# A change to a kernel

A Trainium2 kernel in raw Bass. Each change is traced through the code before it is run; then its result is given, and at the end why.

## The inputs

From the reference program:

~~~python
kernel_name = 'mk_gnn_preln_d4_gnn_r64_a08bd0'
~~~

The reference program's inputs, by name, type and shape:

~~~text
x: float32 [50000, 128]
src: int32 [12500]
dst: int32 [12500]
L0_gnn_W: float32 [128, 128]
L0_gnn_source_scorer: float32 [8, 1, 16]
L0_gnn_target_scorer: float32 [8, 1, 16]
L1_gnn_ctx: float32 [1, 64]
L1_gnn_W1: float32 [128, 128]
L1_gnn_b1: float32 [128]
L1_gnn_W2: float32 [128, 128]
L1_gnn_b2: float32 [128]
L1_gnn_Wg: float32 [64, 128]
L1_gnn_bg: float32 [128]
L1_gnn_Wb: float32 [64, 128]
L2_gnn_W_msg1: float32 [256, 128]
L2_gnn_b_msg1: float32 [128]
L2_gnn_W_msg2: float32 [128, 128]
L2_gnn_b_msg2: float32 [128]
L2_gnn_W_upd1: float32 [256, 128]
L2_gnn_b_upd1: float32 [128]
L2_gnn_W_upd2: float32 [128, 128]
L2_gnn_b_upd2: float32 [128]
L3_gnn_W1: float32 [128, 256]
L3_gnn_b1: float32 [256]
L3_gnn_W2: float32 [256, 128]
L3_gnn_b2: float32 [128]
~~~

## The kernel

This version passes the check below. Parts that the changes do not touch are left out, as marked.

~~~python
import concourse.bass as bass
from concourse import mybir
from contextlib import ExitStack, contextmanager
from collections import namedtuple
def gnn_four_layers(nc, T, out):
    f32, i32, bf16 = mybir.dt.float32, mybir.dt.int32, mybir.dt.bfloat16
    ALU = mybir.AluOpType
    ACT = mybir.ActivationFunctionType
    AX = mybir.AxisListType
    x_in, src_in, dst_in = T["x"], T["src"], T["dst"]
    N, D = x_in.shape
    E = src_in.shape[0]
    H, F = T["L0_gnn_source_scorer"].shape[0], T["L0_gnn_source_scorer"].shape[2]
    P = 125
    TG = 4
    GR = P * TG
    NT, NG = E // P, E // GR
    ND = N // GR
    J = N // H
    NJ = J // P
    GPN = D // F
    GW = D + 2 * H
    FW = H + D
    MW = D + H + 1
# ... lines 25 to 31 left out
    slot_of = dram("slot_of", (N, 1), i32)
# ... lines 33 to 50 left out
    def move(eng, tile, view, sem, store=False):
        for a, z in CUTS:
            if store:
                eng.dma_start(view[a:z], tile[a:z]).then_inc(sem, 16)
            else:
                eng.dma_start(tile[a:z], view[a:z]).then_inc(sem, 16)
    def gather(gp, dst, table, index, limit, sem):
        gp.indirect_dma_start(dst, None, table, bass.IndirectOffsetOnAxis(index, 0), bounds_check=limit,
                              oob_is_err=False).then_inc(sem, 16)
    top = ExitStack()
    with top:
        def sb(name, shape, dt=f32, ctx=top):
            return ctx.enter_context(nc.sbuf_tensor(name, shape, dt))
# ... lines 64 to 76 left out
        w_feat = sb("w_feat", [128, H, GW])
# ... lines 78 to 96 left out
        idx = sb("idx", [128, 6, NT], i32)
        SRC, DST, LAST, SLOT, SRC_SLOT, DST_SLOT = range(6)
# ... lines 99 to 105 left out
        psum = top.enter_context(nc.psum_tensor("psum", [128, 8, 512], f32))
        with phase() as ctx:
# ... lines 108 to 146 left out
            def _(sp):
# ... lines 148 to 189 left out
                sp.dma_start(slot_of.rearrange("(p c) a -> p (c a)", p=P), blank[0:P, :]).then_inc(s_mst, 16)
                sp.wait_ge(s_mst, 16)
            @blk.gpsimd
            def _(gp):
# ... lines 194 to 204 left out
                gp.iota(idx[0:P, SLOT, :], pattern=[[P, NT]], base=0, channel_multiplier=1).then_inc(s_slot, 1)
                gp.wait_ge(s_v, 3 * H + 3)
# ... lines 207 to 212 left out
                def step(ins):
                    steps[0] += 1
                    ins.then_inc(s_v, 1)
                    v.wait_ge(s_v, steps[0])
# ... lines 217 to 263 left out
            def _(pe):
                pe.wait_ge(s_v, 3 * H + 10)
# ... lines 266 to 268 left out
            def _(act):
                act.wait_ge(s_v, 3 * H + 11)
                act.activation(gate[:, :], bg_bc[:, :], ACT.Sigmoid).then_inc(s_sig, 1)
        C = 20
# ... lines 273 to 277 left out
        def start(eng, s, *dma):
            for one in s:
                eng.sem_inc(one, C)
            for many in dma:
                for one in many:
                    eng.sem_inc(one, DONE)
        def before(k):
            return DONE * k + DONE
        def landed(k):
            return DONE * k + 2 * DONE
        def count_one(gp, dst, table, sem):
            gather(gp, dst, table, nowhere[0:P, :], table.shape[0] - 1, sem)
        SL = 5
        SI = NG // SL
        assert NG % SL == 0 and ND % SL == 0
        def in_order(eng, turn, groups=NG):
# ... lines 294 to 314 stand in the diff
        def reused(n):
            return n - SL + 1 + C
        def ln_stats(v, x, ln, s, k):
            for t in range(TG):
                last = v.bn_stats(ln.st[0:P, t, :], x[0:P, t, :])
            last.then_inc(s.st, 1)
            v.wait_ge(s.st, k + 1 + C)
            v.sem_inc(s.hold, 1)
            for t in range(TG):
                last = v.bn_aggr(ln.mv[0:P, t, :], ln.st[0:P, t, :])
            last.then_inc(s.mv, 1)
            v.wait_ge(s.mv, k + 1 + C)
            v.tensor_scalar(ln.var[0:P, :], ln.mv[0:P, :, 1], EPS, None, ALU.add).then_inc(s.var, 1)
        def ln_power(gp, ln, s, k):
            gp.wait_ge(s.var, k + 1 + C)
            gp.sem_inc(s.order, 1)
            gp.tensor_tensor(ln.rstd[0:P, :], ln.var[0:P, :], neghalf[0:P, :], ALU.pow).then_inc(s.rstd, 1)
        def ln_apply(v, x, ln, scale, xn, done):
            for t in range(TG):
                last = v.tensor_scalar(xn[0:P, t, :], x[0:P, t, :], ln.mv[0:P, t, 0:1], scale[0:P, t:t + 1],
                                       ALU.subtract, ALU.mult)
            last.then_inc(done, 1)
        TV = TG // 2
        def ln_apply_first(v, x, ln, xn, done, shifted):
            v.scalar_tensor_tensor(ln.shift[0:P, TV:TG], ln.mv[0:P, TV:TG, 0], -1.0, ln.rstd[0:P, TV:TG],
                                   ALU.mult, ALU.mult).then_inc(shifted, 1)
            for t in range(TV):
                last = v.tensor_scalar(xn[0:P, t, :], x[0:P, t, :], ln.mv[0:P, t, 0:1], ln.rstd[0:P, t:t + 1],
                                       ALU.subtract, ALU.mult)
            last.then_inc(done, 1)
        def ln_apply_rest(act, x, ln, xn, done):
            for t in range(TV, TG):
                last = act.activation(xn[0:P, t, :], x[0:P, t, :], ACT.Identity, bias=ln.shift[0:P, t:t + 1],
                                      scale=ln.rstd[0:P, t:t + 1])
            last.then_inc(done, 1)
        def ln_buffers(ctx, name, n):
# ... lines 351 to 353 left out
            rstd = sb(f"{name}_rstd", [128, n, TG], ctx=ctx)
            shift = sb(f"{name}_shift", [128, n, TG], ctx=ctx)
            Norm = namedtuple("Norm", "st mv var rstd shift")
            return [Norm(st[:, b], mv[:, b], var[:, b], rstd[:, b], shift[:, b]) for b in range(n)]
        def transposes(pe, ps, x):
            for t in range(TG):
                last = pe.transpose(ps[:, t * P:(t + 1) * P], x[0:P, t, :], ident[0:P, 0:P])
            return last
        def rows_times(pe, ps, cols, w, start=True, stop=True):
            for t in range(TG):
                last = pe.matmul(ps[0:P, t * D:(t + 1) * D], cols[:, t * P:(t + 1) * P], w, start=start,
                                 stop=start or (stop and t == TG - 1))
            return last
        def bias_rows(pe, ps, which):
            pe.matmul(ps[0:P, :], ones3[:, 0:P], bias_parts[:, which, :], start=True, stop=False)
        def flat(x):
            return x.rearrange("p t d -> p (t d)")
        def bank(b):
# ... lines 372 to 379 stand in the diff
            hT = sb("f_hT", [128, L, GR], ctx=ctx)
# ... lines 381 to 387 stand in the diff
            d_tgt = dma_counters(ctx, "f_targets_stored", 2)
            d_map, d_xs, d_xst = sem("f_map_written", ctx), sem("f_xsrc_gathered", ctx), sem("f_xsrc_stored", ctx)
            xv = x_in.rearrange("(h j) d -> j h d", h=H)
            tabv = feat_tab.rearrange("(j g) c -> j g c", g=GPN)
            tgtv = tgt_tab.rearrange("(j g) h -> j g h", g=GPN)
            xsv = slots(xsrc_d)
# ... lines 394 to 400 stand in the diff
                        move(sp, xr[:, b], xv[bass.ds((2 * i + j) * P, P), 4 * q:4 * q + 4, :], d_x[b])
# ... lines 402 to 488 stand in the diff
                K = 3
                LAYERS = 2 if taps else 3
                KU = 2 if taps else 4
                R = 5
                NI = groups // L
                TASKS, PRODUCTS = K * L, LAYERS * L
                assert groups % L == 0 and PRODUCTS % R == 0 and PRODUCTS % 2 == 0 and L >= 5
                res = sb(prefix + "_res", [128, L, TG, D], ctx=ctx)
                ln = ln_buffers(ctx, prefix, L)
                xn = sb(prefix + "_xn", [128, L, TG, D], ctx=ctx)
                hT = sb(prefix + "_hT", [128, 2, GR], ctx=ctx)
                uT = sb(prefix + "_uT", [128, R, 2, GR], ctx=ctx)
                hid = sb(prefix + "_hid", [128, L, TG, D], ctx=ctx) if taps else None
                if map_reads:
                    cur = sb(prefix + "_cur", [128, L, 2, TG], i32, ctx=ctx)
                    got = sb(prefix + "_got", [128, L, 2, TG], i32, ctx=ctx)
                    d_got = dma_counters(ctx, prefix + "_slots_read", L)
                s = counters(ctx, prefix, "st mv var rstd order shift xn xa tr hT u uT leaky rows res htr hid cur got")
# ... lines 507 to 522 left out
                def _(sp):
                    with sp.Fori(0, NI) as i:
                        for b in range(L):
                            if taps:
                                sp.wait_ge(s.xn, norm_of(i, b - L) + 1 + C)
                                sp.wait_ge(s.xa, norm_of(i, b - L) + 1 + C)
                            else:
                                sp.wait_ge(d_out[b], before(i))
                            move(sp, res[:, b], src[L * i + b], d_x[b])
                        if taps:
                            for t in range(TASKS + 4):
                                if t < TASKS:
                                    sp.wait_ge(s.xn, norm_of(i, t) + 1 + C)
# ... lines 536 to 541 left out
                    for b in range(L):
                        if taps:
                            sp.wait_ge(d_xn[b], before(K * NI))
                            sp.wait_ge(d_hid[b], before(NI))
                        else:
                            sp.wait_ge(d_out[b], before(NI))
                @blk.vector
                def _(v):
                    start(v, s, d_x, d_out, d_xn, d_hid)
                    with v.Fori(0, NI) as i:
                        for t in range(-1, PRODUCTS + 3):
# ... lines 553 to 560 left out
                            if t + 1 < TASKS:
                                q = t + 1
                                v.wait_ge(s.rstd, norm_of(i, q) + 1 + C)
                                if taps:
                                    v.wait_ge(d_xn[q % L], before(K * i + q // L))
# ... lines 566 to 574 left out
                        for q in range(PRODUCTS + 4, TASKS):
                            v.wait_ge(s.rstd, norm_of(i, q) + 1 + C)
                            v.wait_ge(d_xn[q % L], before(K * i + q // L))
                            ln_apply_first(v, res[:, q % L], ln[q % L], xn[:, q % L], s.xn, s.shift)
                @blk.gpsimd
                def _(gp):
                    with gp.Fori(0, NI) as i:
                        for t in range(TASKS):
# ... lines 583 to 587 left out
                            if t < L:
                                gp.tensor_copy(cur[0:P, b], idx[0:P, SRC:DST + 1, bass.ds(TG * n, TG)]).then_inc(s.cur, 1)
                                gp.wait_ge(s.cur, n + 1 + C)
                                gp.sem_inc(s.order, 1)
# ... lines 592 to 601 left out
                def _(pe):
# ... lines 603 to 605 left out
                    with pe.Fori(0, NI) as i:
                        for t in range(PRODUCTS + 2):
# ... lines 608 to 619 left out
                            if t >= 2:
# ... lines 621 to 625 left out
                                ps = bank(4 + r % 2)
                                bias_rows(pe, ps, BIAS[k])
                                for half, w in enumerate(W_ROW[k]):
                                    last = rows_times(pe, ps, uT[:, r % R, half], w, start=False,
                                                      stop=half == len(W_ROW[k]) - 1)
                                last.then_inc(s.rows, 1)
                                if taps and k == 0:
                                    pe.wait_ge(s.hid, L * i + r - 1 + C)
                                    for c in range(TG):
                                        last = pe.transpose(bank(6 + r % 2)[0:P, c * D:(c + 1) * D],
# ... lines 636 to 669 left out
        LAYERS = range(3)
        CHAIN = 2 * len(LAYERS)
        def node_chain(ctx, prefix, first, groups, banks):
            xin = sb(prefix + "_xin", [128, SL, TG, D], ctx=ctx)
            res = sb(prefix + "_res", [128, SL, TG, D], ctx=ctx)
            xn = sb(prefix + "_xn", [128, len(LAYERS), TG, D], ctx=ctx)
            hT = sb(prefix + "_hT", [128, len(LAYERS), GR], ctx=ctx)
# ... lines 677 to 686 left out
            TR, COL, ROW = banks
# ... lines 688 to 735 left out
            def products(pe, late):
# ... lines 737 to 747 left out
                for k in LAYERS:
                    for i, b, n in late(2 * k + 1):
# ... lines 750 to 754 left out
                        for half, w in enumerate(W_ROW[k]):
                            last = rows_times(pe, bank(ROW[k]), uT[:, k + half], w, start=False,
                                              stop=half == len(W_ROW[k]) - 1)
                        last.then_inc(s[k].rows, 1)
            def evacuations(act, late):
                for k in LAYERS:
                    for i, b, n in late(2 * k + 1):
                        act.wait_ge(s[k].tr, n + 1 + C)
                        act.activation(hT[:, k, :], bank(TR[k])[:, 0:GR], ACT.Relu).then_inc(s[k].hT, 1)
# ... lines 764 to 779 left out
        GROUPS_ALONE = (NG, ND)
        with phase() as ctx:
            groups = GROUPS_ALONE[1] - GROUPS_ALONE[0]
# ... lines 783 to 791 left out
                def step(late):
                    chain.norms(v, late)
                    chain.residuals(v, late)
                    chain.leaky(v, late)
# ... lines 796 to 804 left out
                def step(late):
                    chain.evacuations(act, late)
                    chain.norms_rest(act, late)
# ... lines 808 to 814 left out
        def run_sums(pe, ps, m, sel):
            for t in range(TG):
                last = pe.matmul(ps[:, t * P:(t + 1) * P], m[0:P, t, :], sel[0:P, t * P:(t + 1) * P],
                                 start=True, stop=True)
            return last
        def run_carry(v, ps, sums, s, b, n, tiles=range(TG)):
            for t in tiles:
                before_it = sums[:, b, t * P - 1:t * P] if t else sums[:, (b - 1) % SL, GR - 1:GR]
                v.wait_ge(s.sum, TG * n + t + 1 + C)
                v.scalar_tensor_tensor(sums[:, b, t * P:(t + 1) * P],
                                       same_bc[:, bass.ds(GR * n + t * P, P)], before_it,
                                       ps[:, t * P:(t + 1) * P], ALU.mult, ALU.add).then_inc(s.sum, 1)
        def stage_indices(gp, cur, which, s, n, k=1):
            gp.tensor_copy(cur, idx[0:P, which, tiles(n)]).then_inc(s.cur, 1)
            gp.wait_ge(s.cur, k * (n + 1) + C)
            gp.sem_inc(s.order, 1)
        with phase() as ctx:
            fs = sb("a_fs", [128, SL, TG, FW], ctx=ctx)
            fd = sb("a_fd", [128, SL, TG, H], ctx=ctx)
            xd = sb("a_xd", [128, SL, TG, D], ctx=ctx)
            cur = sb("a_cur", [128, SL, 2, TG], i32, ctx=ctx)
            z = sb("a_z", [128, SL, TG, H], ctx=ctx)
            zn = sb("a_zn", [128, SL, TG, H], ctx=ctx)
            ez = sb("a_ez", [128, SL, TG, H], ctx=ctx)
# ... lines 839 to 842 left out
            rw = sb("a_rw", [128, SL, TG, H], ctx=ctx)
# ... lines 844 to 848 left out
            s = counters(ctx, "a", "cur order z zn ez el w msg ones sel selc tot1 totc rw agg x1 deg dv dvs dvl st mv var rstd sc g1n g1")
# ... lines 850 to 855 left out
            chain = node_chain(ctx, "o", GROUPS_A[0], NG, banks=((2, 3, 2), (4, 4, 4, 4), (5, 6, 7)))
            blk = ctx.enter_context(nc.Block())
            @blk.gpsimd
            def _(gp):
                def step(late):
                    for i, b, n in late(0):
                        gp.wait_ge(s.msg, reused(n))
                        gp.sem_inc(s.order, 1)
                        gp.wait_ge(d_x1[b], before(i))
                        gp.sem_inc(s.order, 1)
                        stage_indices(gp, cur[0:P, b], slice(SRC, DST + 1), s, n)
                        for t in range(TG):
                            gather(gp, fs[0:P, b, t, :], feat_tab, cur[0:P, b, 0, t:t + 1], N - 1, d_fs[b])
                    chain.powers(gp, late, lag=1)
                    for i, b, n in late(0):
                        for t in range(TG):
# ... lines 872 to 878 stand in the diff
                        ln_power(gp, ln[b], s, n)
                staggered(gp, step, CHAIN)
            @blk.vector
            def _(v):
                start(v, s)
                for one in (*d_x1, *d_g1):
                    v.sem_inc(one, DONE)
                v.memset(msg[:, :, :, D + H:MW], 1.0).then_inc(s.ones, 1)
                v.memset(tot[:, :, :, :], 0.0).then_inc(s.ones, 1)
                v.wait_ge(s.ones, 2 + C)
                chain.begin(v)
                def step(late):
# ... lines 891 to 897 stand in the diff
                        v.wait_ge(s.dvl, n + 1 + C)
                        v.tensor_copy(dinv_last[0:P, tiles(n)], deg[0:P, b]).then_inc(s.dvs, 1)
                        v.wait_ge(s.rstd, n + 1 + C)
                        v.tensor_tensor(sc[0:P, b], ln[b].rstd[0:P], deg[0:P, b], ALU.mult).then_inc(s.sc, 1)
                        v.wait_ge(s.sc, n + 1 + C)
                        ln_apply(v, xd[:, b], ln[b], sc[:, b], agg[:, b], s.g1n)
                    for i, b, n in late(0):
                        v.wait_ge(s.tot1, TG * n + C)
                        select(v, dst_f, sel, n).then_inc(s.sel, 1)
                        select(v, carry_f, selc, n).then_inc(s.selc, 1)
                        v.wait_ge(d_fs[b], 16 * TG * (i + 1))
                        v.wait_ge(d_fd[b], 16 * TG * (i + 1))
                        v.tensor_tensor(z[0:P, b], fs[0:P, b, :, 0:H], fd[0:P, b], ALU.add).then_inc(s.z, 1)
                        v.wait_ge(s.z, n + 1 + C)
                        v.tensor_scalar(zn[0:P, b], z[0:P, b], 0.0, None, ALU.min).then_inc(s.zn, 1)
                    for i, b, n in late(1):
                        v.wait_ge(s.totc, TG * (n + 1) + C)
                        v.reciprocal(rw[0:P, b], tot[0:P, b, :, D:D + H]).then_inc(s.rw, 1)
                        v.tensor_scalar(deg[0:P, b], tot[0:P, b, :, D + H], 1.0, 1.0, ALU.add, ALU.max).then_inc(s.deg, 1)
                        v.wait_ge(s.rw, n + 1 + C)
                        v.wait_ge(d_g1[b], before(i))
                        v.tensor_tensor(agg[0:P, b].rearrange("p t (h f) -> p t h f", f=F),
                                        tot[0:P, b, :, 0:D].rearrange("p t (h f) -> p t h f", f=F),
                                        rw[0:P, b].unsqueeze(3).broadcast_to((P, TG, H, F)), ALU.mult).then_inc(s.agg, 1)
# ... lines 922 to 930 left out
                    for i, b, n in late(0):
                        v.wait_ge(s.w, n + 1 + C)
                        v.tensor_tensor(msg[0:P, b, :, 0:D].rearrange("p t (h f) -> p t h f", f=F),
                                        fs[0:P, b, :, H:FW].rearrange("p t (h f) -> p t h f", f=F),
                                        msg[0:P, b, :, D:D + H].unsqueeze(3).broadcast_to((P, TG, H, F)), ALU.mult).then_inc(s.msg, 1)
                    for i, b, n in late(1):
                        v.wait_ge(s.x1, n + 1 + C)
                        ln_stats(v, xd[:, b], ln[b], s, n)
                staggered(v, step, CHAIN)
            @blk.scalar
            def _(act):
                def step(late):
                    chain.evacuations(act, late)
# ... lines 944 to 950 stand in the diff
                        act.wait_ge(s.el, 2 * n + 2 + C)
                        act.activation(msg[0:P, b, :, D:D + H], z[0:P, b], ACT.Exp).then_inc(s.w, 1)
                        for t in range(TG):
                            act.wait_ge(s.tot1, TG * n + t + 1 + C)
                            act.activation(tot[0:P, b, t, :], bank(t % 2)[0:P, 0:MW], ACT.Copy).then_inc(s.totc, 1)
                    chain.norms_rest(act, late)
                staggered(act, step, CHAIN)
            @blk.tensor
            def _(pe):
                def step(late):
                    chain.products(pe, late)
                    for i, b, n in late(0):
                        pe.wait_ge(s.sel, n + 1 + C)
                        pe.wait_ge(s.selc, n + 1 + C)
                        pe.wait_ge(s.msg, n + 1 + C)
                        for t in range(TG):
                            ps = bank(t % 2)[0:P, 0:MW]
                            pe.wait_ge(s.totc, TG * n + t - 1 + C)
                            pe.matmul(ps, sel[0:P, t * P:(t + 1) * P], msg[0:P, b, t, :], start=True, stop=False)
                            pe.wait_ge(s.totc, TG * n + t + C)
                            prev = tot[0:P, b, t - 1, :] if t else tot[0:P, (b - 1) % SL, TG - 1, :]
                            pe.matmul(ps, selc[0:P, t * P:(t + 1) * P], prev, start=False, stop=True).then_inc(s.tot1, 1)
                staggered(pe, step, CHAIN)
            @blk.sync
            def _(sp):
# ... lines 976 to 986 stand in the diff
                    sp.wait_ge(d_g1[b], before(SI))
        def convolution(prefix, first, nb_view, self_view, over_tab, x_view, out_views):
            with phase() as ctx:
                hs = sb(prefix + "_hs", [128, SL, TG, D], ctx=ctx)
                gd = sb(prefix + "_gd", [128, SL, TG, D], ctx=ctx)
                xd = None if first else sb(prefix + "_xd", [128, SL, TG, D], ctx=ctx)
                m = sb(prefix + "_m", [128, SL, TG, D], ctx=ctx)
                sel = sb(prefix + "_sel", [128, SL, GR], ctx=ctx)
                sums = sb(prefix + "_sums", [128, SL, GR], ctx=ctx)
                cur = sb(prefix + "_cur", [128, SL, TG], i32, ctx=ctx)
# ... lines 997 to 1000 left out
                s = counters(ctx, prefix, "cur order sel m ps sum rows u dl leaky o st mv var rstd x")
# ... lines 1002 to 1007 left out
                PS_OUT = SL
                blk = ctx.enter_context(nc.Block())
                @blk.sync
                def _(sp):
                    def turn(i, b, n):
                        sp.wait_ge(s.m, reused(n))
                        move(sp, hs[:, b], nb_view[n], d_hs[b])
                        move(sp, gd[:, b], self_view[n], d_gd[b])
                        if not first:
                            sp.wait_ge(s.u, TG * (n - SL + 1) + C)
                            move(sp, xd[:, b], x_view[n], d_xd[b])
                    in_order(sp, turn)
                @blk.gpsimd
                def _(gp):
                    def step(late):
                        for i, b, n in late(0):
                            gp.wait_ge(d_hs[b], landed(i))
                            gp.sem_inc(s.order, 1)
                            stage_indices(gp, cur[0:P, b], SRC_SLOT, s, n)
                            for t in range(TG):
                                gather(gp, hs[0:P, b, t, :], over_tab, cur[0:P, b, t:t + 1], E - 1, d_ov[b])
                        if not first:
                            for i, b, n in late(5):
                                ln_power(gp, ln[b], s, n)
                    staggered(gp, step, 3 if first else 5)
                @blk.vector
                def _(v):
# ... lines 1035 to 1037 left out
                    def step(late):
                        for i, b, n in late(0):
                            v.wait_ge(s.ps, reused(n))
# ... lines 1041 to 1047 left out
                        for i, b, n in late(3):
# ... lines 1049 to 1052 left out
                            else:
                                v.wait_ge(d_xd[b], landed(i))
                                v.wait_ge(d_u[b], before(i))
                        for i, b, n in late(1):
                            v.wait_ge(s.ps, n + 1 + C)
# ... lines 1058 to 1075 left out
                        if not first:
                            for i, b, n in late(6):
                                v.wait_ge(s.rstd, n + 1 + C)
                                v.wait_ge(d_o[b], before(i))
# ... lines 1080 to 1082 left out
                def _(pe):
                    def step(late):
                        for i, b, n in late(0):
                            pe.wait_ge(s.sel, n + 1 + C)
                            pe.wait_ge(s.m, n + 1 + C)
                            pe.wait_ge(s.sum, TG * (n - SL + 1) + 1 + C)
                            run_sums(pe, bank(b), m[:, b], sel[:, b]).then_inc(s.ps, 1)
                        for i, b, n in late(2):
                            pe.wait_ge(s.sum, TG * (n + 1) + 1 + C)
                            pe.wait_ge(s.u, TG * n + C)
                            rows_times(pe, bank(PS_OUT), sums[:, b], w1[:, :] if first else w2g[:, :]).then_inc(s.rows, 1)
                    staggered(pe, step, 2)
                @blk.scalar
                def _(act):
                    def turn(i, b, n):
                        if first:
# ... lines 1099 to 1101 left out
                            for t in range(TG):
                                last = act.activation(o[0:P, b, t, :], u[0:P, b, t, :], ACT.Copy,
# ... lines 1104 to 1114 left out
        def message_layer():
            with phase() as ctx:
# ... lines 1117 to 1119 left out
                cur = sb("m_cur", [128, SL, 2, TG], i32, ctx=ctx)
# ... lines 1121 to 1140 left out
                    def step(late):
                        for i, b, n in late(0):
                            sp.wait_ge(s.trs, reused(n))
                            move(sp, hs[:, b], hsv[n], d_hs[b])
                        for i, b, n in late(2):
                            sp.wait_ge(d_x3[b], before(i))
                            move(sp, xd[:, b], xdv[n], d_xd[b])
# ... lines 1148 to 1150 left out
                    def step(late):
                        for i, b, n in late(0):
                            gp.wait_ge(d_hs[b], landed(i))
                            gp.sem_inc(s.order, 1)
                            gp.wait_ge(s.trd, reused(n))
                            gp.sem_inc(s.order, 1)
                            stage_indices(gp, cur[0:P, b], slice(SRC_SLOT, DST_SLOT + 1), s, n)
                            for t in range(TG):
                                gather(gp, hs[0:P, b, t, :], tab3, cur[0:P, b, 0, t:t + 1], E - 1, d_ov[b])
                            for t in range(TG):
                                gather(gp, hd[0:P, b, t, :], tab3, cur[0:P, b, 1, t:t + 1], E - 1, d_hd[b])
                        for i, b, n in late(4):
                            ln_power(gp, ln[b], s, n)
# ... lines 1164 to 1232 left out
                    def step(late):
                        for i, b, n in late(5):
                            act.wait_ge(s.gn, n + 1 + C)
                            act.activation(flat(m[0:P, b]), flat(m[0:P, b]), ACT.Relu).then_inc(s.g, 1)
                        for i, b, n in late(2):
                            act.wait_ge(s.u2, n + 1 + C)
                            act.activation(vT[:, b, :], bank(PS_U2)[:, 0:GR], ACT.Silu, bias=bu1_col[:, 0:1]).then_inc(s.w, 1)
                        for i, b, n in late(0):
                            act.wait_ge(s.trs, n + 1 + C)
                            act.activation(sT[:, b, :], bank(PS_S)[:, 0:GR], ACT.Relu).then_inc(s.sT, 1)
                            act.wait_ge(s.trd, n + 1 + C)
                            act.activation(dT[:, b, :], bank(PS_D)[:, 0:GR], ACT.Relu).then_inc(s.dT, 1)
                            act.wait_ge(s.u, n + 1 + C)
                            act.activation(vT[:, b, :], bank(PS_U)[:, 0:GR], ACT.Silu, bias=bm1_col[:, 0:1]).then_inc(s.v, 1)
                        for i, b, n in late(5):
                            act.wait_ge(s.g, n + 1 + C)
                            move(act, m[:, b], t4v[n], d_g[b], store=True)
                            move(act, xd[:, b], x3v[n], d_x3[b], store=True)
# ... lines 1251 to 1254 left out
        def isomorphism_layer():
            with phase() as ctx:
# ... lines 1257 to 1259 left out
                cur = sb("g_cur", [128, SL, TG], i32, ctx=ctx)
# ... lines 1261 to 1264 left out
                hT = sb("g_hT", [128, SL, 2, GR], ctx=ctx)
# ... lines 1266 to 1272 left out
                PS_SUM, PS_H, PS_OUT = 0, 2, 4
                blk = ctx.enter_context(nc.Block())
                @blk.sync
                def _(sp):
                    def turn(i, b, n):
# ... lines 1278 to 1284 left out
                def _(gp):
                    def step(late):
                        for i, b, n in late(0):
                            gp.wait_ge(d_hs[b], landed(i))
                            gp.sem_inc(s.order, 1)
                            stage_indices(gp, cur[0:P, b], SRC_SLOT, s, n)
                            for t in range(TG):
                                gather(gp, hs[0:P, b, t, :], tab4, cur[0:P, b, t:t + 1], E - 1, d_ov[b])
                        for i, b, n in late(3):
                            gp.wait_ge(d_out[b], 16 * TG * i + 16)
                            gp.sem_inc(s.order, 1)
                            gp.tensor_copy(at[0:P, b], idx[0:P, LAST, tiles(n)]).then_inc(s.at, 1)
                            gp.wait_ge(s.at, n + 1 + C)
                            gp.sem_inc(s.order, 1)
                            gp.wait_ge(s.x, n + 1 + C)
                            gp.sem_inc(s.order, 1)
                            for t in range(TG):
                                gp.indirect_dma_start(out, bass.IndirectOffsetOnAxis(at[0:P, b, t:t + 1], 0),
                                                      xd[0:P, b, t, :], None, bounds_check=N - 1,
                                                      oob_is_err=False).then_inc(d_out[b], 16)
# ... lines 1305 to 1314 left out
                    def step(late):
                        for i, b, n in late(0):
                            v.wait_ge(s.ps, reused(n))
                            select(v, dst_f, sel[:, b], n).then_inc(s.sel, 1)
                            v.wait_ge(d_hs[b], landed(i))
                            v.wait_ge(d_gd[b], landed(i))
                            v.wait_ge(d_ov[b], 16 * TG * (i + 1))
                            v.scalar_tensor_tensor(flat(m[0:P, b]), flat(hs[0:P, b]), 0.0, flat(gd[0:P, b]),
                                                   ALU.max, ALU.add).then_inc(s.m, 1)
                            v.wait_ge(s.ps, n + 1 + C)
                            run_carry(v, bank(PS_SUM), sums, s, b, n)
                        for i, b, n in late(1):
                            v.wait_ge(s.rows, n + 1 + C)
                            v.wait_ge(d_xd[b], landed(i))
                            v.tensor_tensor(flat(xd[0:P, b]), flat(xd[0:P, b]), bank(PS_OUT)[0:P], ALU.add).then_inc(s.x, 1)
                    staggered(v, step, 1)
                @blk.tensor
                def _(pe):
                    def step(late):
                        for i, b, n in late(1):
                            pe.wait_ge(s.sum, TG * (n + 1) + 1 + C)
                            for half in range(2):
                                pe.wait_ge(s.h, 2 * n + half - 1 + C)
                                pe.matmul(bank(PS_H + half)[:, 0:GR], w31[:, half * D:(half + 1) * D], sums[:, b, :],
                                          start=True, stop=True).then_inc(s.u, 1)
                        for i, b, n in late(0):
                            pe.wait_ge(s.sel, n + 1 + C)
                            pe.wait_ge(s.m, n + 1 + C)
                            pe.wait_ge(s.sum, TG * n + 1 + C)
                            run_sums(pe, bank(PS_SUM), m[:, b], sel[:, b]).then_inc(s.ps, 1)
                        for i, b, n in late(1):
                            pe.wait_ge(s.x, n + C)
                            bias_rows(pe, bank(PS_OUT), BIAS_32)
                            for half in range(2):
                                pe.wait_ge(s.h, 2 * n + half + 1 + C)
                                last = rows_times(pe, bank(PS_OUT), hT[:, b, half], w32[:, half, :], start=False, stop=half == 1)
                            last.then_inc(s.rows, 1)
                    staggered(pe, step, 1)
                @blk.scalar
                def _(act):
                    def turn(i, b, n):
# ... lines 1356 to 1385 left out
~~~

## The check

Each version is built for the chip and then run in the instruction-level simulator with its race detector on. The run must end, and the outputs must be finite and agree with the reference within bounds. A version can fail by a data race, a semaphore race, a deadlock, NaN or inf, wrong values, a read of memory that it has not written, or a refusal by the build. The simulator fills memory that was never written with NaN and refuses most reads of bytes that still belong to an earlier tile.

## Change 1, to the kernel above

~~~diff
--- before.py
+++ after.py
@@ -294,21 +294,21 @@
             with eng.Fori(0, groups // SL) as i:
                 for b in range(SL):
                     turn(i, b, SL * i + b)
-        def staggered(eng, step, most, groups=NG):
+        def staggered(eng, step, most, groups=NG, size=SL):
             def run(i, t, turn=None):
                 def late(k):
-                    c, b = divmod(t - k, SL)
-                    if turn is None or 0 <= SL * (turn + c) + b < groups:
-                        yield i + c, b, SL * (i + c) + b
+                    c, b = divmod(t - k, size)
+                    if turn is None or 0 <= size * (turn + c) + b < groups:
+                        yield i + c, b, size * (i + c) + b
                 step(late)
-            whole = groups // SL
-            peeled = min(whole, -(-most // SL))
+            whole = groups // size
+            peeled = min(whole, -(-most // size))
             for turn in range(peeled):
-                for t in range(SL):
+                for t in range(size):
                     run(turn, t, turn)
             if whole > peeled:
                 with eng.Fori(peeled, whole) as i:
-                    for t in range(SL):
+                    for t in range(size):
                         run(i, t)
             for t in range(most):
                 run(whole, t, whole)
@@ -372,8 +372,8 @@
             return psum[:, b, :]
         with phase() as ctx:
             L = 4
-            NI = NJ // 2
-            assert NI == NG
+            UNITS = NJ * 2
+            assert UNITS // L == NG
             xr = sb("f_x", [128, L, TG, D], ctx=ctx)
             ln = ln_buffers(ctx, "f", L)
             xn = sb("f_xn", [128, L, TG, D], ctx=ctx)
@@ -381,7 +381,8 @@
             tab = sb("f_tab", [128, 2, GPN, FW], ctx=ctx)
             tgt = sb("f_tgt", [128, 2, GPN, H], ctx=ctx)
             xs = sb("f_xs", [128, TG, D], ctx=ctx)
-            cur = sb("f_cur", [128, 4, TG], i32, ctx=ctx)
+            cur_src = sb("f_cur_src", [128, TG], i32, ctx=ctx)
+            cur_map = sb("f_cur_map", [128, 2, TG], i32, ctx=ctx)
             s = counters(ctx, "f", "st mv var rstd order xn tr hT mm feat score cur")
             d_x = dma_counters(ctx, "f_x_loaded", L)
             d_tab = dma_counters(ctx, "f_table_stored", 2)
@@ -394,7 +395,7 @@
             blk = ctx.enter_context(nc.Block())
             @blk.sync
             def _(sp):
-                with sp.Fori(0, NI) as i:
+                with sp.Fori(0, NG) as i:
                     for b in range(L):
                         j, q = b // 2, b % 2
                         sp.wait_ge(s.xn, L * i + b + 1 - L + C)
@@ -402,87 +403,95 @@
                     sp.wait_ge(d_xs, 16 * TG * (i + 1))
                     move(sp, xs, xsv[i], d_xst, store=True)
                 for b in range(2):
-                    sp.wait_ge(d_tab[b], before(NI))
-                    sp.wait_ge(d_tgt[b], before(NI))
-                sp.wait_ge(d_xst, before(NI))
+                    sp.wait_ge(d_tab[b], before(NG))
+                    sp.wait_ge(d_tgt[b], before(NG))
+                sp.wait_ge(d_xst, before(NG))
             @blk.vector
             def _(v):
                 start(v, s, d_x, d_tab, d_tgt, [d_xst])
-                with v.Fori(0, NI) as i:
-                    for b in range(L):
+                def step(late):
+                    for i, b, n in late(2):
+                        v.wait_ge(s.rstd, n + 1 + C)
+                        v.wait_ge(s.tr, n + 1 - L + C)
+                        ln_apply(v, xr[:, b], ln[b], ln[b].rstd, xn[:, b], s.xn)
+                    for i, b, n in late(0):
                         v.wait_ge(d_x[b], landed(i))
-                        ln_stats(v, xr[:, b], ln[b], s, L * i + b)
-                    for b in range(L):
-                        v.wait_ge(s.rstd, L * i + b + 1 + C)
-                        v.wait_ge(s.tr, L * i + b + 1 - L + C)
-                        ln_apply(v, xr[:, b], ln[b], ln[b].rstd, xn[:, b], s.xn)
+                        ln_stats(v, xr[:, b], ln[b], s, n)
+                staggered(v, step, 2, UNITS, L)
             @blk.tensor
             def _(pe):
-                with pe.Fori(0, NI) as i:
-                    for b in range(L + 1):
-                        if b < L:
-                            pe.wait_ge(s.xn, L * i + b + 1 + C)
-                            pe.wait_ge(s.hT, L * i + b - 1 + C)
-                            transposes(pe, bank(b % 2), xn[:, b]).then_inc(s.tr, 1)
-                        if b >= 1:
-                            n, q = L * i + b - 1, (b - 1) % 2
-                            pe.wait_ge(s.hT, n + 1 + C)
-                            pe.wait_ge(s.score, n - 1 + C)
-                            for h in range(4):
-                                last = pe.matmul(psum[0:P, 2 + 2 * q + h // 2, h % 2 * 256:h % 2 * 256 + GW],
-                                                 hT[:, b - 1, h * P:(h + 1) * P], w_feat[:, 4 * q + h, :],
-                                                 start=True, stop=True)
-                            last.then_inc(s.mm, 1)
+                def step(late):
+                    for i, b, n in late(0):
+                        pe.wait_ge(s.xn, n + 1 + C)
+                        pe.wait_ge(s.hT, n - 1 + C)
+                        transposes(pe, bank(b % 2), xn[:, b]).then_inc(s.tr, 1)
+                    for i, b, n in late(1):
+                        q = b % 2
+                        pe.wait_ge(s.hT, n + 1 + C)
+                        pe.wait_ge(s.score, n - 1 + C)
+                        for h in range(4):
+                            last = pe.matmul(psum[0:P, 2 + 2 * q + h // 2, h % 2 * 256:h % 2 * 256 + GW],
+                                             hT[:, b, h * P:(h + 1) * P], w_feat[:, 4 * q + h, :],
+                                             start=True, stop=True)
+                        last.then_inc(s.mm, 1)
+                staggered(pe, step, 1, UNITS, L)
             @blk.scalar
             def _(act):
-                with act.Fori(0, NI) as i:
-                    for b in range(L + 1):
-                        if b < L:
-                            act.wait_ge(s.tr, L * i + b + 1 + C)
-                            act.wait_ge(s.mm, L * i + b + 1 - L + C)
-                            act.activation(hT[:, b, :], bank(b % 2)[:, 0:GR], ACT.Relu).then_inc(s.hT, 1)
-                        if b >= 1:
-                            n, j, q = L * i + b - 1, (b - 1) // 2, (b - 1) % 2
-                            if q == 0:
-                                act.wait_ge(d_tab[j], before(i))
-                                act.wait_ge(d_tgt[j], before(i))
-                            act.wait_ge(s.mm, n + 1 + C)
-                            ps = psum[0:P, 2 + 2 * q:4 + 2 * q, :].rearrange("p a (h c) -> p (a h) c", h=2)
-                            act.activation(
-                                tab[0:P, j, :, H:FW].rearrange("p g (h f) -> p h g f", f=F)[:, 4 * q:4 * q + 4],
-                                ps[:, :, 0:D].rearrange("p h (g f) -> p h g f", f=F), ACT.Copy).then_inc(s.feat, 1)
-                            act.activation(
-                                tab[0:P, j, :, 4 * q:4 * q + 4].rearrange("p g h -> p h g"),
-                                ps[:, :, D + H:GW], ACT.Copy).then_inc(s.feat, 1)
-                            act.activation(
-                                tgt[0:P, j, :, 4 * q:4 * q + 4].rearrange("p g h -> p h g"),
-                                ps[:, :, D:D + H], ACT.Copy).then_inc(s.score, 1)
-                            if q == 1:
-                                act.wait_ge(s.feat, 2 * n + 2 + C)
-                                act.wait_ge(s.score, n + 1 + C)
-                                move(act, tab[:, j], tabv[bass.ds((2 * i + j) * P, P), :, :], d_tab[j], store=True)
-                                move(act, tgt[:, j], tgtv[bass.ds((2 * i + j) * P, P), :, :], d_tgt[j], store=True)
+                def step(late):
+                    for i, b, n in late(0):
+                        act.wait_ge(s.tr, n + 1 + C)
+                        act.wait_ge(s.mm, n + 1 - L + C)
+                        act.activation(hT[:, b, :], bank(b % 2)[:, 0:GR], ACT.Relu).then_inc(s.hT, 1)
+                    for i, b, n in late(1):
+                        j, q = b // 2, b % 2
+                        if q == 0:
+                            act.wait_ge(d_tab[j], before(i))
+                            act.wait_ge(d_tgt[j], before(i))
+                        act.wait_ge(s.mm, n + 1 + C)
+                        ps = psum[0:P, 2 + 2 * q:4 + 2 * q, :].rearrange("p a (h c) -> p (a h) c", h=2)
+                        act.activation(
+                            tab[0:P, j, :, H:FW].rearrange("p g (h f) -> p h g f", f=F)[:, 4 * q:4 * q + 4],
+                            ps[:, :, 0:D].rearrange("p h (g f) -> p h g f", f=F), ACT.Copy).then_inc(s.feat, 1)
+                        act.activation(
+                            tab[0:P, j, :, 4 * q:4 * q + 4].rearrange("p g h -> p h g"),
+                            ps[:, :, D + H:GW], ACT.Copy).then_inc(s.feat, 1)
+                        act.activation(
+                            tgt[0:P, j, :, 4 * q:4 * q + 4].rearrange("p g h -> p h g"),
+                            ps[:, :, D:D + H], ACT.Copy).then_inc(s.score, 1)
+                        if q == 1:
+                            act.wait_ge(s.feat, 2 * n + 2 + C)
+                            act.wait_ge(s.score, n + 1 + C)
+                            move(act, tab[:, j], tabv[bass.ds((2 * i + j) * P, P), :, :], d_tab[j], store=True)
+                            move(act, tgt[:, j], tgtv[bass.ds((2 * i + j) * P, P), :, :], d_tgt[j], store=True)
+                staggered(act, step, 1, UNITS, L)
             @blk.gpsimd
             def _(gp):
+                def step(late):
+                    for i, b, n in late(0):
+                        if b == 0:
+                            gp.wait_ge(d_xst, before(i))
+                            gp.sem_inc(s.order, 1)
+                            gp.tensor_copy(cur_src[0:P, :], idx[0:P, SRC, bass.ds(TG * i, TG)]).then_inc(s.cur, 1)
+                            gp.wait_ge(s.cur, 2 * i + 1 + C)
+                            gp.sem_inc(s.order, 1)
+                        if b == 2:
+                            gp.wait_ge(d_map, 16 * TG * i + 16)
+                            gp.sem_inc(s.order, 1)
+                            gp.tensor_copy(cur_map[0:P, :, :], idx[0:P, LAST:SLOT + 1, bass.ds(TG * i, TG)]).then_inc(s.cur, 1)
+                            gp.wait_ge(s.cur, 2 * i + 2 + C)
+                            gp.sem_inc(s.order, 1)
+                        for t in range(2 * b % TG, 2 * b % TG + 2):
+                            if b < 2:
+                                gather(gp, xs[0:P, t, :], x_in, cur_src[0:P, t:t + 1], N - 1, d_xs)
+                            else:
+                                gp.indirect_dma_start(slot_of, bass.IndirectOffsetOnAxis(cur_map[0:P, 0, t:t + 1], 0),
+                                                      cur_map[0:P, 1, t:t + 1], None, bounds_check=N - 1,
+                                                      oob_is_err=False).then_inc(d_map, 16)
+                    for i, b, n in late(1):
+                        ln_power(gp, ln[b], s, n)
                 count_one(gp, xs[0:P, 0, :], x_in, d_map)
-                with gp.Fori(0, NI) as i:
-                    gp.wait_ge(d_xst, before(i))
-                    gp.sem_inc(s.order, 1)
-                    gp.wait_ge(d_map, 16 * TG * i + 16)
-                    gp.sem_inc(s.order, 1)
-                    gp.tensor_copy(cur[0:P, :, :], idx[0:P, 0:4, bass.ds(TG * i, TG)]).then_inc(s.cur, 1)
-                    gp.wait_ge(s.cur, i + 1 + C)
-                    gp.sem_inc(s.order, 1)
-                    for t in range(TG):
-                        gather(gp, xs[0:P, t, :], x_in, cur[0:P, SRC, t:t + 1], N - 1, d_xs)
-                        if t % 2 == 1:
-                            ln_power(gp, ln[t // 2], s, L * i + t // 2)
-                    for t in range(TG):
-                        gp.indirect_dma_start(slot_of, bass.IndirectOffsetOnAxis(cur[0:P, LAST, t:t + 1], 0),
-                                              cur[0:P, SLOT, t:t + 1], None, bounds_check=N - 1,
-                                              oob_is_err=False).then_inc(d_map, 16)
-                        if t % 2 == 1:
-                            ln_power(gp, ln[2 + t // 2], s, L * i + 2 + t // 2)
+                gp.wait_ge(d_map, 16)
+                staggered(gp, step, 1, UNITS, L)
                 gp.wait_ge(d_map, 16 * TG * NG + 16)
         def row_chain(prefix, src, groups, L, dst=None, taps=None, map_reads=False):
             with phase() as ctx:
@@ -872,7 +881,7 @@
                             gather(gp, fd[0:P, b, t, :], tgt_tab, cur[0:P, b, 1, t:t + 1], N - 1, d_fd[b])
                         for t in range(TG):
                             gather(gp, xd[0:P, b, t, :], x_in, cur[0:P, b, 1, t:t + 1], N - 1, d_xd[b])
-                    for i, b, n in late(2):
+                    for i, b, n in late(3):
                         gp.wait_ge(s.deg, n + 1 + C)
                         gp.sem_inc(s.order, 1)
                         gp.tensor_tensor(dv[0:P, b], deg[0:P, b], neghalf[0:P, :], ALU.pow).then_inc(s.dv, 1)
@@ -891,7 +900,7 @@
                     chain.norms(v, late)
                     chain.residuals(v, late)
                     chain.leaky(v, late)
-                    for i, b, n in late(3):
+                    for i, b, n in late(4):
                         v.wait_ge(s.dv, n + 1 + C)
                         v.tensor_copy(dinv[0:P, tiles(n)], dv[0:P, b]).then_inc(s.dvs, 1)
                         v.tensor_tensor(deg[0:P, b], dv[0:P, b], islast[0:P, tiles(n)], ALU.mult).then_inc(s.dvl, 1)
@@ -944,7 +953,7 @@
                     for i, b, n in late(0):
                         act.wait_ge(s.zn, n + 1 + C)
                         act.activation(ez[0:P, b], zn[0:P, b], ACT.Exp).then_inc(s.ez, 1)
-                    for i, b, n in late(3):
+                    for i, b, n in late(4):
                         act.wait_ge(s.g1n, n + 1 + C)
                         act.activation(flat(agg[0:P, b]), flat(agg[0:P, b]), ACT.Relu).then_inc(s.g1, 1)
                     for i, b, n in late(0):
@@ -976,11 +985,11 @@
                 def step(late):
                     for i, b, n in late(0):
                         chain.load(sp, i, b, n)
-                    for i, b, n in late(3):
+                    for i, b, n in late(4):
                         sp.wait_ge(s.g1, n + 1 + C)
                         move(sp, xd[:, b], x1v[n], d_x1[b], store=True)
                         move(sp, agg[:, b], t1v[n], d_g1[b], store=True)
-                staggered(sp, step, 3)
+                staggered(sp, step, 4)
                 chain.stored(sp)
                 for b in range(SL):
                     sp.wait_ge(d_x1[b], before(SI))
~~~

### Trace

1. Hunks in order.
- `staggered` gains `size=SL`. The divisor, group bound, peel count and trip length use it.
- Phase f: `NI` is replaced by `UNITS = NJ * 2` with an assert. `cur` is split into `cur_src` and `cur_map`.
- Phase f sp: only the loop bound is renamed.
- Phase f vector, tensor, scalar and gpsimd go from plain `Fori` to `staggered(..., UNITS, L)`. They touch `xr`, `ln`, `xn`, `hT`, `tab`, `tgt`, banks 0 to 5, and `s.cur`, `d_map`, `d_xs`, `d_xst`.
- Phase a: the gpsimd `late(2)` becomes `late(3)`. The `late(3)` blocks on vector, scalar and sync become `late(4)`, and sync's `most` goes from 3 to 4.

2. `staggered` itself. With the default size every old caller gets the old numbers.
With size 4 and most 2, `peeled = -(-2//4) = 1`. Turn 0, t=0, late(2): divmod(-2,4) = (-1,2), 4*(-1)+2 < 0, so it is skipped. At t=2 it yields unit 0.
In the loop from i=1, t=0, late(2) yields i-1, b=2, n=4i-2.
The tail has t=0,1: late(2) gives units 4NG-2 and 4NG-1, while late(0) gives 4NG, which is not < UNITS.
Every unit is visited once. The assert holds because the old one needed NJ//2 == NG and UNITS//4 is NJ//2. An odd NJ would need a remainder, but the passing code covered all data with NJ//2 trips of two, so NJ = 2NG and UNITS = 4NG.

3. Vector, phase f. Step n does the apply of n-2, then the stats of n.
Does the load run early enough? sync loads slot b of trip i after `L * i + b + 1 - L + C`, so unit n's load waits for the apply of n-4, which is vector step n-2. That precedes step n.
Is `xn[:, b]` free? `s.tr >= n+1-L+C` means the transpose of n-4 is done.
Is `ln[b].rstd` overwritten too soon? gpsimd's power of n waits for `s.var` n+1, raised at vector step n. The apply of n-4 was two steps earlier on that engine, with stats waits in between. `mv` slot b is rewritten in step n, while the apply just before used slot (n-2)%4. The slots differ.

4. Tensor and scalar. PE step n transposes n into bank b%2 after `s.hT >= n-1+C`, so the evacuation of n-2, the bank's last user, is complete. Because 4 is even, b%2 equals n%2 across the wrap.
Then the product of n-1 goes to banks 2+2q, 3+2q after `s.score` shows n-3 evacuated. `s.feat` is raised earlier on the in-order scalar queue, so it is covered.
The new feature is at the trip edge: transpose 4i+4 now comes before product 4i+3. Can it stall? It needs `s.xn` 4i+5, i.e. vector step 4i+6, which needs transpose 4i (done), gpsimd step 4i+5 and the loads. None of these waits for product 4i+3. The wait on hT of 4i+2 is scalar step 4i+2. No cycle.
Scalar writes `hT[:, b]` for n after product n-4. Its evacuation of n-1 follows transpose n, matching PE's order.

5. Stores in phase f. In `late(1)` with t=0, b=3, i is i-1: j=1, q=1, row (2(i-1)+1)*P, which is right for unit 4i-1. `d_tab[j]` is awaited at q=0 for the same i, `before(i)`, i.e. the earlier stores of that slot. Before the store, `s.feat >= 2n+2+C` covers both feature copies of every unit up to n. The tail stores unit 4NG-1, and sync waits `before(NG)`.

6. gpsimd, phase f. Trip i: b=0 copies SRC, `s.cur` 2i+1. b=1 gathers t=2,3 (`2*b%TG` = 2). b=2 copies LAST and SLOT, 2i+2, and scatters t=0,1. b=3 scatters t=2,3. There are four gathers and four scatters, as before.
`cur_src` reuse: `d_xst >= before(i)` follows sync's wait `16 * TG * (i + 1)` of the prior trip, so all four gathers have landed, and the store has read `xs`.
`cur_map` reuse: `d_map >= 64i+16` is the full total of scatters plus the count gather, so partial increments cannot satisfy it.
Slice `LAST:SLOT + 1` is indices 2 and 3, shape [125,2,4] on both sides. Column 0 is LAST and column 1 SLOT, as used.
The count gather into `xs[...,0,:]` is closed by `gp.wait_ge(d_map, 16)` before the first step. That wait has no `s.order` increment after it, but the next wait is followed by one before any access.

7. Can gpsimd stall at b=0? Step 4i waits for the store of trip i-1. sync must first issue loads of trip i-1, the last needing the apply of unit 4i-5: vector step 4i-3, gpsimd step 4i-4. Both are earlier. The power of 4i-1 comes after this wait, yet nothing in sync's trip i-1 needs it. Trips 0 and NG-1 fit the same pattern.

8. Phase a, lateness. Stats of n are at vector step n+1, the power at gpsimd step n+3, the apply at vector step n+4, relu and stores at step n+4. Does a five-slot buffer survive? `deg[b]` is rewritten for n+5 at step n+6, and `agg[b]` at n+6 after `d_g1 before(i)`. `xd[b]` is regathered at gpsimd step n+5 after `d_x1 before(i)`. `dv[b]` is next written at step n+8. `ln[b]` is rewritten at n+6. All come after n+4.

9. Is the tighter distance a deadlock? gpsimd step t now needs the x1 store of t-5, from sync step t-1, scalar step t-1, vector step t-1. Vector's `late(4)` there needs gpsimd step t-2 and precedes its own late(0). Scalar's relu at t-1 waits for `zn` of t-1, whose gathers are in gpsimd step t-1, not t. The relu stands before `norms_rest`, so a norm wait at the end of that step does not hold it.
`chain.norms` runs before vector's `late(4)`, and `chain.powers(..., lag=1)` runs after gpsimd's new wait. If norms at step t-1 needed powers at gpsimd step t, a cycle would close. The bodies are left out; scalar's order (evacuation first, rest last) suits norms at step t fed by powers at step t, which stays acyclic.
sync's `chain.load` of t-1 precedes the store. Its wait is left out too.

10. Tails of phase a. sync, most 4: tail t=0..3, late(4) gives groups NG-4 to NG-1 and turn whole-1, t=4 gives NG-5. All groups are stored. The others run CHAIN = 6 tail steps, enough for 4. `d_x1` and `d_g1` final waits match five stores per turn.

11. Space: phase f's index buffers shrink from 64 to 48 bytes per partition. No semaphore is added.

12. Weighing: no printed line shows a fault. The riskiest access is the phase a regather of `xd[b]` one step after its store, closed by `gp.wait_ge(d_x1[b], before(i))`. The residual risk is a cycle through the unseen chain code. The forecast is a pass.

Verdict before the run: it passes the check (chance of passing: 80 in 100).

### Result

The version passed the check.

## Why change 1 passed

A near version failed with a data race:

~~~text
RaceCondition: Single-core race (core 0)
WRITE(f_xs) without proper synchronization with prior op WRITE(f_xs) that updates f_map_written to 16, but this WRITE only waited on f_map_written >= 0. Both are SDMA packets (numbered per (queue, engine) ring, over the whole run, in the order their producers registered them): prior is packets on SWDGE queue 0 (qPoolDynamic) engines 0,1,2,3,4 (#0 on engine 0); current is packets on SWDGE queue 0 (qPoolDynamic) engines 5,6,7,8,9 (#1 on engine 0): the two DMAs spray these bytes over their engines differently (or the simulator does not know which engine moves which byte of one of them, as for a D [cut]
[cut]
~~~

From that version to this one:

~~~diff
--- before.py
+++ after.py
@@ -491,4 +491,5 @@
                         ln_power(gp, ln[b], s, n)
                 count_one(gp, xs[0:P, 0, :], x_in, d_map)
+                gp.wait_ge(d_map, 16)
                 staggered(gp, step, 1, UNITS, L)
                 gp.wait_ge(d_map, 16 * TG * NG + 16)
~~~

The easiest place to break was `xs[0:P, 0, :]` in phase f. `count_one(gp, xs[0:P, 0, :], x_in, d_map)` is an indirect DMA with that destination. The next writer is the gather at b == 0, t = 0, into the same slice.

The old loop put `gp.wait_ge(d_map, 16 * TG * i + 16)`, 16 at i = 0, before all gathers. The change moves that wait to `b == 2`, behind the four gathers. The first `gp.wait_ge(d_xst, before(i))` says nothing about `d_map`, so only the new `gp.wait_ge(d_map, 16)` orders the two writes.

The near version lacks exactly that line. Its message names two writes of `f_xs`, the earlier one raising `f_map_written` to 16 and the later having waited only for `>= 0`. The message does not print the later instruction; likely it is the t = 0 gather.

The deciding rule comes from the message and from the Trainium skill's page on DMA: two DMAs on one queue that write the same bytes are not ordered by the queue, and only the full completion count shows that data has landed. Here the engine groups differ too, 0 to 4 against 5 to 9.

Later gathers are kept apart by `d_xst`, and `cur_map` by the full `d_map` total.

On a chip. No chip run of this version is shown, and a pass in the simulator leaves that open.

The trace in hindsight. The forecast was right. Step 6 decided it: it saw that the count gather writes `xs[...,0,:]` and closed that with `gp.wait_ge(d_map, 16)`, the very line the near version lacks. It did not mention that the old loop's `d_map` wait had given this order before it moved to `b == 2`. Step 12 ranked the regather of `xd[b]` as riskier.

The recounts agree: `d_map` 64i+16, `s.cur` 2i+1 and 2i+2, the tail units, 64 against 48 bytes.

Step 9 rested partly on the left-out bodies of `chain.norms`, `chain.powers` and `chain.load`. The pass settles the doubt about a cycle there, in the simulator only.

To carry over. When a semaphore wait is moved later in a queue to split a block, list every DMA that now issues before it, a priming DMA before the loop included, and find what else orders each pair that writes the same bytes.
